# A change to a kernel

A Trainium2 kernel in raw Bass. Each change is traced through the code before it is run; then its result is given, and at the end why.

## The inputs

From the reference program:

~~~python
kernel_name = 'mk_decoder_postln_d2_seqx_r4_a55b09'
~~~

The reference program's inputs, by name, type and shape:

~~~text
x: float32 [4, 1024, 256]
ctx_1024: float32 [4, 77, 256]
L0_attn_rel_pos: float32 [1]
L0_attn_Wq: float32 [256, 256]
L0_attn_Wk: float32 [256, 256]
L0_attn_Wv: float32 [256, 256]
L0_attn_Wo: float32 [256, 256]
L0_xattn_W_out: float32 [256, 256]
L0_xattn_b_out: float32 [256]
L0_ffn_router_w: float32 [256, 64]
L0_ffn_router_b: float32 [64]
L0_ffn_w1: float32 [64, 256, 64]
L0_ffn_b1: float32 [64, 64]
L0_ffn_w2: float32 [64, 64, 256]
L0_ffn_b2: float32 [64, 256]
L0_ffn_sw1: float32 [2, 256, 512]
L0_ffn_sb1: float32 [2, 512]
L0_ffn_sw2: float32 [2, 512, 256]
L0_ffn_sb2: float32 [2, 256]
L1_attn_w_q: float32 [64, 256]
L1_attn_w_k: float32 [64, 256]
L1_attn_w_v: float32 [64, 256]
L1_attn_w_o: float32 [256, 64]
L1_attn_gate: float32 [1]
L1_attn_memory: float32 [64, 64]
L1_attn_memory_norm: float32 [64]
L1_xattn_W_q: float32 [256, 256]
L1_xattn_W_k: float32 [256, 256]
L1_xattn_W_v: float32 [256, 256]
L1_xattn_W_o: float32 [256, 256]
L1_xattn_b_o: float32 [256]
L1_ffn_router_w: float32 [8, 256]
L1_ffn_w_gate: float32 [8, 512, 256]
L1_ffn_w_up: float32 [8, 512, 256]
L1_ffn_w_down: float32 [8, 256, 512]
~~~

## The kernel

This version passes the check below. Parts that the changes do not touch are left out, as marked.

~~~python
from contextlib import ExitStack
import numpy as np
import concourse.bass as bass
from concourse import mybir
F32 = mybir.dt.float32
ALU = mybir.AluOpType
ACT = mybir.ActivationFunctionType
AX = mybir.AxisListType
P = 128
NB, SEQ, DM = 4, 1024, 256
NT = NB * SEQ
KC = DM // P
# ... lines 13 to 18 left out
STEPS = SEQ // P
LN_EPS = 1e-5
CLIP = 1e-6
E0, H0, HS, ES = 64, 64, 512, 2
E1, H1, K1 = 8, 512, 2
K0 = 8
R0 = 2 * P
PAIRS0 = (NT * K0 // R0 + E0) // 2
# ... lines 27 to 40 left out
def take(nc, sems, name):
    sems.append(nc.alloc_semaphore(name))
    return sems[-1]
class Step:
    def __init__(self, eng, sem):
        self.eng, self.sem, self.n = eng, sem, 0
    def __call__(self, ins):
        self.n += 1
        ins.then_inc(self.sem, 1)
        self.eng.wait_ge(self.sem, self.n)
# ... lines 51 to 68 left out
    ("sc", 1, 1), ("mix", 0, 1), ("wo", 0, 0),
    ("sc", 1, 2), ("pv", 1, 1), ("up", 0, 0),
    ("sc", 1, 3), ("wo", 0, 1), ("cwt", 2, 0), ("pv", 1, 2), ("wout", 1, 0), ("b2", 2, 0), ("b2", 2, 1),
    ("pv", 1, 3), ("wout", 1, 1), ("ln1", 0, 0),
]
SEQUENCE1 = [
    ("x1t", 2, 0), ("x1t", 2, 1), ("wout", 3, 0), ("wout", 3, 1), ("q", 2, 0), ("rank", 4, 0), ("q", 2, 1),
    ("ln2", 3, 0), ("put", 4, 0), ("lqk", 1, 0), ("mx", 2, 0), ("lv", 1, 0), ("sig", 1, 0), ("x2t", 3, 0),
    ("mx", 2, 1), ("x2t", 3, 1), ("kvt", 1, 0), ("rt", 3, 0), ("mx", 2, 2), ("tri", 1, 0), ("tri", 1, 1),
    ("mx", 2, 3), ("num", 1, 0), ("num", 1, 1), ("top", 3, 0), ("mt", 2, 0), ("up", 1, 0),
    ("sc", 2, 0), ("ct", 1, 0), ("x0t", 0, 0), ("x0t", 0, 1),
    ("sc", 2, 1), ("wo", 1, 0), ("wo", 1, 1), ("pv", 2, 0),
# ... lines 81 to 87 stand in the diff
    plan = Banks(prep_jobs + bank_jobs(order), {"wide": ["w"], "narrow": [0, 1, 2, 3]})
    score_scale = 1.0 if first else float(XD) ** -0.5
    E = experts
    R, K = (R0, K0) if first else (R1, K1)
    TS = NB * P
    with ExitStack() as ctx:
        def sb(name, shape, dt=F32):
            return ctx.enter_context(nc.sbuf_tensor(f"{name}_{layer}", shape, dt))
        def sem(name):
            return take(nc, sems, f"{name}_{layer}")
        wide = ctx.enter_context(nc.psum_tensor(f"wide_{layer}", [P, 4, 512], F32))
        psum = {k: ctx.enter_context(nc.psum_tensor(f"bank{k}_{layer}", [P, 512], F32)) for k in range(4)}
        psum["w"] = wide
        ident = sb("ident", [P, P])
# ... lines 102 to 119 left out
        z2 = [sb("z2", [P, NB, DM])]
# ... lines 121 to 135 left out
        before = sb("before", [P, P])
# ... lines 137 to 144 left out
        counts = sb("counts", [P, NB + 1, E])
        place = sb("place", [P, NB, E])
        slot = sb("slot", [P, NB, K])
        if first:
            xt = sb("xt", [P, 2, KC, TS])
            wqk = sb("wqk", [P, KC, 2 * DM])
            wv = sb("wv", [P, KC, DM])
            wo = sb("wo", [P, KC, DM])
            scale_qk = sb("scale_qk", [P, 4, P])
            decay_s = sb("decay_s", [P, 2])
            block_mask = sb("block_mask", [P, P])
            state_mask = sb("state_mask", [P, 2, 4, RD])
            router_b = sb("router_b", [P, E])
            b2 = sb("b2", [E, DM])
            sb2 = sb("sb2", [P, 2, DM])
            qk = sb("qk", [P, 4, TS])
# ... lines 161 to 167 stand in the diff
            state = sb("state", [P, NB, 2, 4, RD])
            ot = sb("ot", [P, KC, TS])
            x2s = sb("x2s", [P, NB, DM])
            rest = sb("rest", [P, NB, E])
            cw = sb("cw", [P, NB, E])
            cwt = sb("cwt", [E, TS])
            qt = x1t
        else:
            xt = sb("xt", [P, KC, TS])
            wlin = sb("wlin", [P, KC, 3, MEM])
            wo = sb("wo", [P, DM])
# ... lines 179 to 203 left out
            placed = sb("placed", [P, NB, K1, E])
# ... lines 205 to 221 left out
        sent_rows = [sem(f"sent_rows{k}") for k in range(1 if first else 2)]
        mask_done = sem("mask_done")
        slot_done = sem("slot_done")
        scattered = [sem(f"scattered{k}") for k in range(3 if first else 2)]
        if first:
            cw_done = sem("cw_done")
            sent_cols = sem("sent_cols")
            sent_place, sent_cw = sem("sent_place"), sem("sent_cw")
            blank = [sem(f"blank{i}") for i in range(STEPS)]
# ... lines 231 to 234 left out
        def filled(eng, job):
            k, use = plan.place[job]
            eng.wait_ge(full[k], use + 1)
            return psum[k]
        def emptied(eng, job):
            k, use = plan.place[job]
            eng.wait_ge(free[k], use + 1)
# ... lines 242 to 245 left out
        def blanks(i):
            most = [(NB * P * K0 * (n + 1) // R0 + E - 1) // 8 + 1 for n in range(STEPS)]
            return range(most[i - 1] if i else 0, most[i])
        def clearing(n):
            if n < 3:
                return [(0, at) for at in blanks(0)[(n * 10 + 2) // 3:((n + 1) * 10 + 2) // 3]]
            return [(n - 2, at) for at in blanks(n - 2)] if n - 2 < STEPS else []
        loads = [(ident[:], d["ident"]), (head_mask[:], d["head_mask"]), (causal[:], d["causal"]),
# ... lines 254 to 256 left out
        if first:
            loads += [(wqk[:, :, 0:DM], col(d["wq"])), (wqk[:, :, DM:], col(d["wk"])), (wv[:], col(d["wv"])),
                      (wo[:], col(d["wo"])), (scale_qk[:, 0:2], d["decay_q"]), (decay_s[:], d["decay_s"]),
                      (block_mask[:], d["block_mask"]),
                      (router_b[:], d["router_b"].broadcast_to([P, E])), (b2[:], d["b2"]),
                      (sb2[:], d["sb2"]),
                      (ctx_rows, d["ctx"].rearrange("b k n -> k b n"))]
        else:
            loads += [(wlin[:, :, 0], col(d["wq1"])), (wlin[:, :, 1], col(d["wk1"])), (wlin[:, :, 2], col(d["wv1"])),
                      (wq[:], col(d["wq"])), (wk[:], col(d["wk"])), (wv[:], col(d["wv"])),
                      (mem_norm[:], d["mem_norm_rows"]), (gate[:], d["gate"]), (iota[:], d["iota"])]
            for h in range(2):
                rows_h = slice(h * MEM, (h + 1) * MEM)
                loads += [(wo[rows_h], d["wo1"]), (memory[rows_h, 0:MEM], d["memory"]),
# ... lines 271 to 277 stand in the diff
                span = slice(i * P, (i + 1) * P)
                sp.dma_start(x[:, i % 2], src[:, span, :].rearrange("b s n -> s b n")).then_inc(x_in[i % 2], 16)
            def load_t(i):
                span = slice(i * P, (i + 1) * P)
                if first:
                    for b in range(NB):
                        sp.dma_start(xt[:, i % 2, :, b * P:(b + 1) * P],
                                     src_t[b, :, span].rearrange("(c p) n -> p c n", p=P)).then_inc(xt_in[i % 2], 16)
            load(0)
            load_t(0)
            for dst_ap, src_ap in loads:
                sp.dma_start(dst_ap, src_ap).then_inc(consts, 16)
# ... lines 290 to 295 left out
            for n in range(STEPS + 3):
                i = n - 2 if first else n - 3
                if first:
                    for k, at in clearing(n):
                        sp.dma_start(lists[at * 8 * R0:(at + 1) * 8 * R0, :].rearrange("(p t) n -> p t n", p=P),
                                     zero[:].unsqueeze(1).broadcast_to([P, 8 * R0 // P, DM])).then_inc(blank[k], 16)
# ... lines 302 to 306 left out
                if first and 1 <= i <= STEPS:
                    sp.wait_ge(slot_done, i)
                    sp.dma_start(route[i - 1, 0], place[:].rearrange("p b e -> p (b e)")).then_inc(sent_place, 16)
                if 0 <= i < STEPS:
                    span = slice(i * P, (i + 1) * P)
                    if first:
                        emptied(sp, ("x2t", i, 0))
                        emptied(sp, ("x2t", i, 1))
                        for b in range(NB):
                            at = b * SEQ + i * P
                            sp.dma_start(dst_t[:, at:at + P].rearrange("(c p) n -> p c n", p=P),
                                         x2t[:, :, b * P:(b + 1) * P]).then_inc(sent_cols, 16)
                        sp.wait_ge(cw_done, i + 1)
                        sp.dma_start(route[i, 1], cw[:].rearrange("p b e -> p (b e)")).then_inc(sent_cw, 16)
                        emptied(sp, ("b2", i, 0))
                        emptied(sp, ("b2", i, 1))
                        sp.dma_start(out_rows[span], x2s[:]).then_inc(sent_rows[0], 16)
                    else:
                        sp.wait_ge(x2_done, NB * (i + 1))
                        sp.dma_start(out_rows[span], x2[:, i % 2]).then_inc(sent_rows[i % 2], 16)
# ... lines 327 to 334 left out
            for k, done in enumerate(sent_rows):
                sp.wait_ge(done, 16 * len(range(k, STEPS, len(sent_rows))))
            if first:
                sp.wait_ge(sent_cols, 64 * STEPS)
                sp.wait_ge(sent_place, 16 * STEPS)
                sp.wait_ge(sent_cw, 16 * STEPS)
        @block.gpsimd
        def _(pool):
# ... lines 343 to 363 left out
            for stage, i, part_no in order:
# ... lines 365 to 373 left out
                if stage == "put" and first and i < STEPS - 1:
                    pool.wait_ge(slot_done, i + 1)
                    pool.wait_ge(blank[i], 16 * len(blanks(i)))
                    for b in range(NB):
                        for k in range(0, 5) if part_no == 0 else range(5, K0):
                            pool.indirect_dma_start(
                                out=lists, out_offset=bass.IndirectOffsetOnAxis(ap=slots[:, b, i, k:k + 1], axis=0),
                                in_=z2[i % 3][:, b, :], in_offset=None).then_inc(scattered[i % 3], 16)
                if stage == "put" and not first:
                    pool.wait_ge(slot_done, i + 1)
                    for b in range(NB):
                        for k in range(K1):
                            pool.indirect_dma_start(
                                out=lists, out_offset=bass.IndirectOffsetOnAxis(ap=slots[:, b, i, k:k + 1], axis=0),
                                in_=x2[:, i % 2, b, :], in_offset=None).then_inc(scattered[i % 2], 16)
            if not first:
# ... lines 390 to 397 stand in the diff
            def move(out, in_, job):
                empties(nc.scalar.activation(out, in_, ACT.Copy), job)
            if not first:
                act.wait_ge(consts, 16 * len(loads))
                nc.scalar.activation(small[:, 0:1], gate[:], ACT.Exp, scale=-1.0).then_inc(gate_exp, 1)
            for job in order:
                stage, i, p = job
                pair = slice(2 * p, 2 * p + 2)
                if stage in ("v", "kt"):
                    ps = filled(act, job)
                    move((v if stage == "v" else kr)[:, pair], ps[:].rearrange("p (b n) -> p b n", b=2), job)
                if stage == "mix":
                    ps = filled(act, job)
                    move(ot[:, :, p * 2 * P:(p + 1) * 2 * P], ps[:].rearrange("p (c n) -> p c n", c=KC), job)
                if stage in ("x0t", "x1t", "x2t"):
                    out = {"x0t": xt, "x1t": x1t, "x2t": x2t}[stage]
                    ps = filled(act, job)
                    if stage == "x2t" and first and i:
                        act.wait_ge(sent_cols, 64 * i)
# ... lines 417 to 451 left out
                if stage == "ln2":
                    act.wait_ge(rstd[1], i + 1)
                    if not first and i >= 2:
                        act.wait_ge(scattered[i % 2], 16 * NB * K1 * (i // 2))
                        act.wait_ge(sent_rows[i % 2], 16 * (i // 2))
                    for b in range(NB):
                        nc.scalar.activation(z2[i % 3][:, b] if first else x2[:, i % 2, b], z2[i % len(z2)][:, b], ACT.Identity,
                                             bias=rs[:, 1, 3, b:b + 1], scale=rs[:, 1, 1, b:b + 1])\
                            .then_inc(x2_done, 1)
        @block.vector
        def _(dve):
# ... lines 463 to 494 left out
            make(nc.vector.tensor_reduce(sel_at[:], ident[:].rearrange("p (r n) -> p n r", r=4)[:, 0:4], AX.X, ALU.add))
# ... lines 496 to 498 left out
            make(nc.vector.memset(counts[:], 0.0))
# ... lines 500 to 537 left out
            for job in order:
# ... lines 539 to 598 left out
                if stage == "wout":
                    dve.wait_ge(x1b_done, i + 1)
                    ago = 3 if first else 1
                    if i >= ago:
                        dve.wait_ge(x2_done, NB * (i + 1 - ago))
                        if first:
                            emptied(dve, ("b2", i - ago, 1))
                            filled(dve, ("x2t", i - ago, 1))
                            dve.wait_ge(scattered[i % 3], 16 * NB * K0 * (i // 3))
                    norm_sums(1, job, z2[i % ago], x1b[:, i % ahead])
# ... lines 609 to 642 left out
                if stage == "top" and first:
# ... lines 644 to 648 left out
                    if i:
                        dve.wait_ge(sent_cw, 16 * i)
                    nc.vector.tensor_tensor(cw[:], rest[:], tsum[:, 1].unsqueeze(2).broadcast_to([P, NB, E]),
                                            ALU.mult).then_inc(cw_done, 1)
                    for b in range(NB):
                        ins = nc.vector.tensor_tensor(counts[:, b + 1], counts[:, b], chosen[:, b], ALU.add)
                        if b < NB - 1:
                            step(ins)
                    ins.then_inc(mask_done, 1)
                if stage == "top" and not first:
# ... lines 659 to 668 left out
                    for b in range(NB):
                        ins = nc.vector.tensor_tensor(counts[:, b + 1], counts[:, b], chosen[:, b], ALU.add)
                        if b < NB - 1:
                            step(ins)
                    ins.then_inc(mask_done, 1)
                if stage == "rank":
# ... lines 675 to 690 left out
                    if first and i:
                        dve.wait_ge(sent_place, 16 * i)
# ... lines 693 to 698 left out
                    step(nc.vector.tensor_tensor(base[:], base[:], book[:, 1], ALU.add))
                    step(nc.vector.tensor_tensor(late[:], late[:], book[:, 2].unsqueeze(1)
                                                 .broadcast_to([P, NB, E]), ALU.mult))
                    step(nc.vector.tensor_tensor(place[:], place[:], late[:], ALU.add))
                    if first:
                        step(nc.vector.tensor_tensor(place[:], place[:], chosen[:], ALU.mult))
                        for b in range(NB):
                            ins = nc.vector.max(slot[:, b], place[:, b])
                        step(ins)
                    else:
                        step(nc.vector.tensor_tensor(placed[:], hot[:],
# ... lines 710 to 717 stand in the diff
                        dve.wait_ge(sent_rows[0], 16 * i)
                    pair = slice(2 * p, 2 * p + 2)
                    empties(nc.vector.tensor_tensor(x2s[:, pair], ps[:].rearrange("p (b n) -> p b n", b=2),
                                                    z2[i % 3][:, pair], ALU.add), job)
        @block.tensor
        def _(pe):
            mm, tr = nc.tensor.matmul, nc.tensor.transpose
            def take_bank(job):
                k, use = plan.place[job]
                if use:
                    pe.wait_ge(free[k], use)
# ... lines 729 to 749 left out
            for job in order:
# ... lines 751 to 770 left out
                if stage == "kt":
                    for a in range(2, 4):
                        emptied(pe, ("qk", i, a))
                    for bb in range(2):
                        for c in range(KC):
                            ins = tr(out[:, (bb * KC + c) * P:(bb * KC + c + 1) * P], qk[:, 2 + c, toks(2 * p + bb)],
                                     ident[:])
# ... lines 778 to 824 left out
                if stage in ("x0t", "x1t", "x2t"):
# ... lines 826 to 829 left out
                    for bb in range(2):
                        b = 2 * p + bb
                        of = x[:, i % 2, b] if stage != "x2t" else z2[i % 3][:, b] if first else x2[:, i % 2, b]
                        for c in range(KC):
                            ins = tr(out[:, (bb * KC + c) * P:(bb * KC + c + 1) * P], of[:, c * P:(c + 1) * P], ident[:])
# ... lines 835 to 847 left out
                if stage == "kvt":
                    pe.wait_ge(sig_done, i + 1)
                    emptied(pe, ("lv", i, 0))
                    for n, of in enumerate((sig[:, 1, 0], sig[:, 1, 1], vt[:, 0:P], vt[:, P:])):
                        ins = tr(out[:, n * P:(n + 1) * P], of, ident[:])
# ... lines 853 to 885 left out
                if stage == "ct":
                    pe.wait_ge(comb_done, 2 * (i + 1))
                    for b in range(2):
                        ins = tr(out[:, b * P:(b + 1) * P], comb[:, 2 * b:2 * b + 2].rearrange("p b n -> p (b n)"),
                                 ident[:])
# ... lines 891 to 917 left out
                if stage == "mt":
                    emptied(pe, ("mx", i, NB - 1))
                    for b in range(NB):
                        ins = tr(out[:, toks(b)], peak[:, b], ident[:])
# ... lines 922 to 961 left out
                if stage == "rank":
                    pe.wait_ge(mask_done, i + 1)
                    mm(out[:, 0:NB * E], before[:], chosen[:].rearrange("p b e -> p (b e)"), start=True, stop=False)
                    ins = mm(out[:, 0:NB * E], ones_sq[:], counts[:, 0:NB].rearrange("p b e -> p (b e)"), start=False,
                             stop=True)
                    ins = mm(out[:, NB * E:(NB + 2) * E].rearrange("p (a e) -> p a e", a=2), ones_sq[:],
                             counts[:, 0::NB], start=True, stop=True)
                    fills(ins, job)
                if stage == "cwt":
                    pe.wait_ge(cw_done, i + 1)
                    for b in range(NB):
                        ins = tr(out[0:E, toks(b)], cw[:, b], ident[:])
                    fills(ins, job)
                if stage == "b2":
                    emptied(pe, ("cwt", i, 0))
# ... lines 977 to 982 stand in the diff
def feed_order():
    begun = (PAGES_OF_STEP[0] + 1) // 2
    order, unit, eighth = [], [0], [0]
    def units(n):
        for _ in range(n):
            if unit[0] <= TOTAL:
                order.append(("unit", unit[0]))
                if unit[0] and unit[0] % UNITS == 0:
                    order.append(("base", unit[0] // UNITS - 1))
                unit[0] += 1
    def sums(n):
        for _ in range(n):
            if eighth[0] < STEPS * K0 and ("base", eighth[0] // K0) in order:
                order.append(("sum", eighth[0]))
                if eighth[0] >= K0 and eighth[0] % K0 == 4:
                    order.append(("norm", eighth[0] // K0 - 1))
# ... lines 999 to 1003 left out
            order.append(("weigh", j - 1))
        if j < begun:
            units(1 if j % 6 == 5 else 0)
        else:
            units((j - begun + 1) * 3 // 4 - (j - begun) * 3 // 4)
        if j >= begun + 2:
            sums(1)
    while unit[0] <= TOTAL:
        units(1)
        sums(1)
    sums(STEPS * K0)
# ... lines 1015 to 1021 stand in the diff
    with ExitStack() as ctx:
        def sb(name, shape, dt=F32):
            return ctx.enter_context(nc.sbuf_tensor(f"e_{name}", shape, dt))
        def sem(name):
            return take(nc, sems, f"e_{name}")
        def bank(name):
            return ctx.enter_context(nc.psum_tensor(f"e_{name}", [P, 512], F32))
        xp = [bank(f"xp{h}") for h in range(2)]
        hp = bank("hp")
        yp = [bank(f"yp{h}") for h in range(2)]
        sp_h = bank("sp_h")
        sp_y = [bank(f"sp_y{k}") for k in range(2)]
        picked = spare[:, 0:NG * NB * DM].rearrange("p (g b n) -> p g b n", g=NG, b=NB)
        acc = [spare[:, n:n + NB * DM].rearrange("p (b n) -> p b n", b=NB) for n in (4096, 5120, 7168)]
        same = last_x2.rearrange("p b n -> p (b n)").rearrange("p (b k e) -> p b k e", b=2, k=K0)
        ident = sb("ident", [P, P])
        routed = sb("routed", [P, 2, 2, NB * E0])
        slots_f = sb("slots_f", [P, NB, STEPS, K0])
        tile_no = sb("tile_no", [P, NB * K1])
        w2 = sb("w2", [P, E0, DM + 1])
        b1 = sb("b1", [P, 2, E0 // 2])
# ... lines 1043 to 1049 left out
        w1s = sb("w1s", [P, NW, 2, KC, H0])
# ... lines 1051 to 1053 left out
        passed = y[:].rearrange("p a b c n -> p (a b c n)")[:, 0:2 * STEPS * E0].rearrange("p (h n) -> p h n", h=2)
        sw1 = sb("sw1", [P, KC, ES * HS])
        sw2 = sb("sw2", [P, UNITS, DM])
        sb1 = sb("sb1", [P, UNITS])
# ... lines 1058 to 1064 left out
        w2_in = sem("w2_in")
# ... lines 1066 to 1077 left out
        acc_first = [sem(f"acc_first{k}") for k in range(NA)]
        acc_in = [sem(f"acc_in{k}") for k in range(NA)]
# ... lines 1080 to 1083 left out
        weighed = sem("weighed")
        routed_in = [sem(f"routed_in{k}") for k in range(2)]
        stats_done, mv_done, ve_done, rstd = sem("stats_done"), sem("mv_done"), sem("ve_done"), sem("rstd")
        out_done = sem("out_done")
        stored = [sem(f"stored{k}") for k in range(NA)]
        ready = sem("ready")
        loads = [(sw1[:, :, e * HS:(e + 1) * HS], d["sw1"][e].rearrange("(c p) n -> p c n", p=P)) for e in range(ES)]
        loads += [(sw2[:], d["sw2"].rearrange("e (c p) n -> p (e c) n", p=P)), (sb1[:], d["sb1"])]
        loads2 = [(ident[:], d["ident"]), (tile_no[:], d["tile_no"].rearrange("p b k -> p (b k)"))]
        for h in range(2):
            for q in range(2):
                loads2.append((b1[h * H0:(h + 1) * H0, q], d["b1"][q * H0:(q + 1) * H0, :]))
# ... lines 1096 to 1102 stand in the diff
        def _(sp):
            def load_shared(s):
                for b in range(NB):
                    at = b * SEQ + s * P
                    sp.dma_start(sx[:, s % 2, :, b * P:(b + 1) * P],
                                 src_t[:, at:at + P].rearrange("(c p) n -> p c n", p=P)).then_inc(sx_in[s % 2], 16)
            def load_pair(j):
                if j >= NX:
                    for h in range(2):
                        sp.wait_ge(x_full[h], j - NX + 1)
                for h in range(2):
                    sp.dma_start(x[:, j % NX, h], rows_of(lists, 2 * j + h)).then_inc(x_in[j % NX], 16)
            def store_pair(j):
# ... lines 1116 to 1136 stand in the diff
            for kind, n in order:
                if kind == "pair":
                    if n + NX < PAIRS:
                        load_pair(n + NX)
                    if n:
                        store_pair(n - 1)
                if kind == "weigh" and n % 6 == 0 and n // 6 + 1 < STEPS:
                    sp.wait_ge(weighed, n)
                    load_route(n // 6 + 1)
                if kind == "unit" and n and n % UNITS == 0 and shared < STEPS:
                    sp.wait_ge(sh_full, n)
                    load_shared(shared)
                    shared += 1
            store_pair(PAIRS - 1)
            for n in range(NY):
# ... lines 1152 to 1162 stand in the diff
            def scale(s):
                pool.wait_ge(mv_done, s + 1)
                nc.gpsimd.tensor_tensor(mv[:, s % 2, :, 2], mv[:, s % 2, :, 1], eps[:], ALU.add).then_inc(ve_done, 1)
                pool.wait_ge(ve_done, s + 1)
                nc.gpsimd.tensor_tensor(mv[:, s % 2, :, 3], mv[:, s % 2, :, 2], half[:], ALU.pow).then_inc(rstd, 1)
            def store(s):
                pool.wait_ge(out_done, s + 1)
                pool.dma_start(out_by_step[s * P:(s + 1) * P], acc[s % NA]).then_inc(stored[s % NA], 16)
            def load_base(s):
                pool.wait_ge(stored[s % NA], 16 * (s // NA))
                pool.dma_start(acc[s % NA], by_step[s * P:(s + 1) * P]).then_inc(acc_in[s % NA], 16)
            for c in range(STEPS * K0):
                s, k = c // K0, c % K0
# ... lines 1176 to 1182 left out
                if s >= 2 and k == 3 and s - 2 + NA < STEPS:
                    load_base(s - 2 + NA)
# ... lines 1185 to 1194 left out
            for k in range(NA):
                pool.wait_ge(stored[k], 16 * len(range(k, STEPS, NA)))
        def turn_out(move, eng, h, j):
            eng.wait_ge(x_full[h], j + 1)
            move(xt[:, j % 2, h].rearrange("p c (t n) -> p t c n", t=2),
                 xp[h][:].rearrange("p (t c n) -> p t c n", t=2, c=KC)).then_inc(xt_done[h], 1)
        @block.scalar
        def _(act):
            def move(out, in_):
                return nc.scalar.activation(out, in_, ACT.Copy)
            def rows_out(j):
                if j >= NY:
                    act.wait_ge(sent[j % NY], 32 * (j // NY))
# ... lines 1208 to 1213 stand in the diff
                    act.wait_ge(sh_full, n + 1)
                    nc.scalar.activation(sh[:, n % 2], sp_h[:], ACT.Silu, bias=sb1[:, n % UNITS:n % UNITS + 1])\
                        .then_inc(sh_done, 1)
                if kind == "pair":
                    if n == 0:
                        turn_out(move, act, 1, 0)
                    if n + 1 < PAIRS:
                        turn_out(move, act, 1, n + 1)
                    act.wait_ge(h_full, n + 1)
                    act.wait_ge(staged, 4 * (n + 1))
                    nc.scalar.activation(ht[:, n % 2], hp[:, 0:R0], ACT.Silu, bias=w2s[:, n % NW, DM:DM + 1])\
# ... lines 1225 to 1229 left out
        @block.vector
        def _(dve):
            step = [0]
            def work(ins):
                step[0] += 1
                ins.then_inc(plan, 1)
                dve.wait_ge(plan, step[0])
            def stage(j):
                if j >= NW:
                    dve.wait_ge(y_full, 2 * (j - NW) + 2)
                for h in range(2):
                    lanes = slice(h * H0, (h + 1) * H0)
                    e = dve.value_load(plan_i[0:1, j, h:h + 1], min_val=0, max_val=E0 - 1)
                    nc.vector.tensor_copy(w1s[:, j % NW, h], w1[:, :, bass.ds(e * H0, H0)]).then_inc(staged, 1)
# ... lines 1244 to 1249 stand in the diff
            work(nc.vector.tensor_scalar(number[:, 1:2], tile_no[:, 0:1], 2.0, 1.0, ALU.mult, ALU.add))
            ends = page_ends[:].rearrange("p s e -> p (s e)")
            for h in range(2):
                ins = nc.vector.tensor_scalar(passed[:, h], ends, number[:, h:h + 1], None, ALU.is_le)
            work(ins)
            work(nc.vector.tensor_reduce(sums[:], passed, AX.X, ALU.add))
            work(nc.vector.tensor_copy(of_page_i[:, 0], sums[:]))
            work(nc.vector.tensor_scalar(of_page_i[:, 1], of_page_i[:, 0], E0 - 1, None, ALU.bitwise_and))
            work(nc.vector.tensor_copy(of_page[:], of_page_i[:, 1]))
            dve.wait_ge(turned, 1)
            work(nc.vector.tensor_copy(plan_i[:], hp[0:1, 0:2 * P].rearrange("p (h n) -> p n h", h=2)))
            assert step[0] == PLANNED, step
            def begin():
                dve.wait_ge(w2_in, 32)
                nc.vector.tensor_copy(w2[:].rearrange("p (g q) n -> p q g n", q=2)[:, :, :, DM], b1[:]).then_inc(plan, 1)
                dve.wait_ge(plan, PLANNED + 1)
                dve.wait_ge(w_in, 16)
                stage(0)
                turn_out(nc.vector.tensor_copy, dve, 0, 0)
            for kind, n in order:
# ... lines 1270 to 1275 left out
                if kind == "weigh":
# ... lines 1277 to 1281 left out
                    else:
                        dve.wait_ge(put, 16 * NB * K0)
                    if n % 6 == 0:
                        dve.wait_ge(routed_in[s % 2], 16 * (s // 2 + 1))
                    if part == 0:
                        ins = nc.vector.tensor_tensor(same, place.unsqueeze(2).broadcast_to([P, 2, K0, E0]),
                                                      slots_f[:, pair, s].unsqueeze(3).broadcast_to([P, 2, K0, E0]),
                                                      ALU.is_equal)
                    elif part == 1:
                        ins = nc.vector.tensor_tensor(same, same, cw.unsqueeze(2).broadcast_to([P, 2, K0, E0]), ALU.mult)
# ... lines 1292 to 1294 left out
                if kind == "base":
                    dve.wait_ge(acc_in[n % NA] if n >= NA else acc_first[n], 16 * max(n // NA, 1))
                    dve.wait_ge(sy_full, n + 1)
                    for k in range(2):
                        pair = slice(2 * k, 2 * k + 2)
                        ins = nc.vector.tensor_tensor(acc[n % NA][:, pair], sp_y[k][:].rearrange("p (b n) -> p b n", b=2),
                                                      acc[n % NA][:, pair], ALU.add)
                    ins.then_inc(sy_used, 1)
                if kind == "sum":
                    s, k = n // K0, n % K0
# ... lines 1305 to 1310 left out
                    for b in range(NB):
                        ins = nc.vector.scalar_tensor_tensor(out=acc[s % NA][:, b], in0=picked[:, n % NG, b],
                                                             scalar=weights[:, b, s, k:k + 1], in1=acc[s % NA][:, b],
                                                             op0=ALU.mult, op1=ALU.add)
                    ins.then_inc(summed, 1)
                    if k == K0 - 1:
# ... lines 1317 to 1319 left out
                        for b in range(NB):
                            ins = nc.vector.bn_stats(stats[:, b], acc[s % NA][:, b])
# ... lines 1322 to 1328 left out
                if kind == "norm":
                    dve.wait_ge(rstd, n + 1)
                    for b in range(NB):
                        ins = nc.vector.tensor_scalar(acc[n % NA][:, b], acc[n % NA][:, b], mv[:, n % 2, b, 0:1],
                                                      mv[:, n % 2, b, 3:4], ALU.subtract, ALU.mult)
                    ins.then_inc(out_done, 1)
        @block.tensor
        def _(pe):
            mm, tr = nc.tensor.matmul, nc.tensor.transpose
            def rows_in(j):
                pe.wait_ge(x_in[j % NX], 32 * (j // NX + 1))
                for h in range(2):
                    if j:
                        pe.wait_ge(xt_done[h], j)
                    for t in range(2):
                        for c in range(KC):
                            ins = tr(xp[h][:, (t * KC + c) * P:(t * KC + c + 1) * P],
                                     x[:, j % NX, h, t, c * P:(c + 1) * P], ident[:])
                    ins.then_inc(x_full[h], 1)
            def inward(j):
# ... lines 1349 to 1353 left out
                for c in range(KC):
                    for h in range(2):
                        ins = mm(hp[h * H0:(h + 1) * H0, 0:R0], w1s[:, j % NW, h, c], xt[:, j % 2, h, c],
                                 start=c == 0, stop=c == KC - 1)
                ins.then_inc(h_full, 1)
            def outward(j):
                pe.wait_ge(h_done, j + 1)
                for t in range(2):
                    for h in range(2):
                        lanes = slice(h * H0, (h + 1) * H0)
# ... lines 1364 to 1369 left out
            def shared_in(n):
# ... lines 1371 to 1373 left out
                if n:
                    pe.wait_ge(sh_done, n)
                for c in range(KC):
                    ins = mm(sp_h[:], sw1[:, c, u * P:(u + 1) * P], sx[:, s % 2, c], start=c == 0, stop=c == KC - 1)
                ins.then_inc(sh_full, 1)
            def shared_out(n):
                s, u = n // UNITS, n % UNITS
                pe.wait_ge(sh_done, n + 1)
                if u == 0 and s:
                    pe.wait_ge(sy_used, s)
                for b in range(NB):
                    ins = mm(sp_y[b // 2][:, b % 2 * DM:(b % 2 + 1) * DM], sh[:, n % 2, b * P:(b + 1) * P], sw2[:, u],
# ... lines 1386 to 1391 stand in the diff
                ins = tr(hp[0:1, h * P:(h + 1) * P], of_page[:, h:h + 1], ident[:])
            ins.then_inc(turned, 1)
            pe.wait_ge(consts, 16 * len(loads))
            for kind, n in order:
                if kind == "unit":
                    if n < TOTAL:
                        shared_in(n)
                    if n:
                        shared_out(n - 1)
                if kind == "pair":
                    if n == 0:
                        pe.wait_ge(plan, PLANNED)
# ... lines 1404 to 1435 left out
def gated_phase(nc, sems, d, wg, wu, w_in, lists, page_ends, results, slots, weights, src, dst):
    HC = H1 // P
    I32 = mybir.dt.int32
    NX, NY, NG, NA, NW = 3, 3, 4, 3, 3
    UNITS1 = STEPS * NB
    order = gated_order()
    with ExitStack() as ctx:
        def sb(name, shape, dt=F32):
            return ctx.enter_context(nc.sbuf_tensor(f"d_{name}", shape, dt))
        def sem(name):
            return take(nc, sems, f"d_{name}")
        def bank(name):
            return ctx.enter_context(nc.psum_tensor(f"d_{name}", [P, 512], F32))
# ... lines 1449 to 1451 left out
        ident = sb("ident", [P, P])
        tile_no = sb("tile_no", [P, NB * K1])
# ... lines 1454 to 1465 left out
        acc = sb("acc", [P, NA, NB, DM])
# ... lines 1467 to 1480 left out
        acc_in = [sem(f"acc_in{k}") for k in range(NA)]
# ... lines 1482 to 1485 left out
        out_done, stored = sem("out_done"), [sem(f"stored{k}") for k in range(NA)]
        loads = [(ident[:], d["ident"]), (tile_no[:], d["tile_no"].rearrange("p b k -> p (b k)"))]
        PLANNED = 6
        by_step = src.rearrange("(b s) n -> s b n", b=NB)
        block = ctx.enter_context(nc.Block())
        def page(dram, T):
            return dram[T * R1:(T + 1) * R1, :]
        @block.sync
        def _(sp):
# ... lines 1495 to 1498 left out
            def load_base(s):
                if s >= NA:
                    sp.wait_ge(stored[s % NA], 16 * NB * (s // NA))
                sp.dma_start(acc[:, s % NA], by_step[s * P:(s + 1) * P]).then_inc(acc_in[s % NA], 16)
# ... lines 1503 to 1510 left out
            for s in range(NA):
                load_base(s)
            for kind, n in order:
# ... lines 1514 to 1520 left out
                if kind == "out":
                    s, b = n // NB, n % NB
                    if b == 1 and s and s - 1 + NA < STEPS:
                        load_base(s - 1 + NA)
                    sp.wait_ge(out_done, n + 1)
                    at = b * SEQ + s * P
                    sp.dma_start(dst[at:at + P, :], acc[:, s % NA, b]).then_inc(stored[s % NA], 16)
            for k in range(NA):
                sp.wait_ge(stored[k], 16 * NB * len(range(k, STEPS, NA)))
            for k in range(NY):
                sp.wait_ge(sent[k], 16 * len(range(k, PAGES1, NY)))
        @block.gpsimd
# ... lines 1533 to 1559 left out
        @block.scalar
# ... lines 1561 to 1573 left out
        @block.vector
        def _(dve):
# ... lines 1576 to 1582 left out
            work(nc.vector.tensor_scalar(passed[:], page_ends[:].rearrange("p s e -> p (s e)"), tile_no[:, 0:1], None,
# ... lines 1584 to 1602 left out
            dve.wait_ge(w_in, 48)
            stage(0)
            for kind, n in order:
# ... lines 1606 to 1617 left out
                if kind == "sum":
                    s, b = n // NB, n % NB
                    sum_of = acc[:, s % NA, b]
                    if b == 0:
                        dve.wait_ge(acc_in[s % NA], 16 * (s // NA + 1))
# ... lines 1623 to 1633 left out
                if kind == "norm":
                    s, b = n // NB, n % NB
                    dve.wait_ge(rstd, n + 1)
                    nc.vector.tensor_scalar(acc[:, s % NA, b], acc[:, s % NA, b], mv[:, n % 4, 0:1], mv[:, n % 4, 3:4],
                                            ALU.subtract, ALU.mult).then_inc(out_done, 1)
        @block.tensor
        def _(pe):
            mm, tr = nc.tensor.matmul, nc.tensor.transpose
            wd_flat = wd[:].rearrange("p a n -> p (a n)")
            def rows_in(T):
# ... lines 1644 to 1646 left out
                for c in range(KC):
                    ins = tr(xp[:, c * P:(c + 1) * P], x[:, T % NX, c * P:(c + 1) * P], ident[:])
# ... lines 1649 to 1675 left out
            tr(hp[0:1, 0:P], of_page[:], ident[:]).then_inc(turned, 1)
# ... lines 1677 to 1685 left out
def decoder(nc, a, out):
    def scratch(name, shape):
        return nc.dram_tensor(name, shape, F32, kind="Internal").ap()
    res1, res1_t = scratch("res1", [NT, DM]), scratch("res1_t", [DM, NT])
    lists0, results0 = scratch("lists0", [ROWS0, DM]), scratch("results0", [ROWS0, DM])
    mid = scratch("mid", [NT, DM])
    route0 = scratch("route0", [STEPS, 2, P, NB * E0])
    res2 = scratch("res2", [NT, DM])
    layer0 = {k: a[k] for k in ("ident", "head_mask", "causal", "ctx_t", "ctx", "decay_q", "decay_s", "block_mask", "before",
                                "ones_sq")}
    layer0.update(wq=a["L0_wq"], wk=a["L0_wk"], wv=a["L0_wv"], wo=a["L0_wo"], wout=a["L0_wout"], bout=a["L0_bout"],
                  router=a["L0_router"], router_b=a["L0_router_b"], b2=a["L0_b2"], sb2=a["L0_sb2"])
    layer1 = {k: a[k] for k in ("ident", "head_mask", "ctx_t", "causal", "iota", "before", "ones_sq")}
    layer1.update(wq1=a["L1_mq"], wk1=a["L1_mk"], wv1=a["L1_mv"], wo1=a["L1_mo"], gate=a["L1_gate"],
                  memory=a["L1_memory"], mem_norm=a["L1_norm"], mem_norm_rows=a["L1_norm_rows"],
                  wq=a["L1_wq"], wk=a["L1_wk"], wv=a["L1_wv"], wout=a["L1_wout"], bout=a["L1_bout"],
                  router=a["L1_router"])
    with ExitStack() as ctx:
        big = ctx.enter_context(nc.sbuf_tensor("big", [P, 4 * 4096], F32))
        sems = []
        def end_phase():
            nc.clear_and_free_semaphores(sems)
            nc.all_engine_barrier()
            sems.clear()
        w_in = ctx.enter_context(nc.semaphore("w_in"))
        page_ends0 = ctx.enter_context(nc.sbuf_tensor("page_ends0", [P, STEPS, E0], F32))
        slots0 = ctx.enter_context(nc.sbuf_tensor("slots0", [P, NB, STEPS, K0], mybir.dt.uint32))
        weights0 = ctx.enter_context(nc.sbuf_tensor("weights0", [P, NB, STEPS, K0], F32))
        page_ends1 = ctx.enter_context(nc.sbuf_tensor("page_ends1", [P, STEPS, E1], F32))
        slots1 = ctx.enter_context(nc.sbuf_tensor("slots1", [P, NB, STEPS, K1], mybir.dt.uint32))
        weights1 = ctx.enter_context(nc.sbuf_tensor("weights1", [P, NB, STEPS, K1], F32))
        halves = [big[:, n * 8192:(n + 1) * 8192] for n in range(2)]
        as_cols = [t.rearrange("p (c n) -> p c n", c=KC) for t in halves]
        def load_layer0(sp):
            sp.dma_start(as_cols[0], a["L0_w1"].rearrange("(c p) n -> p c n", p=P)).then_inc(w_in, 16)
# ... lines 1721 to 1733 stand in the diff
        end_phase()
        gated_phase(nc, sems, dict(wd=a["L1_wd"], ident=a["ident"], tile_no=a["dest"]), as_cols[0], as_cols[1], w_in,
                    lists0, page_ends1, results0, slots1, weights1, res2, out)
def shape_constants():
    gamma = 1.0 - 2.0 ** (-5.0 - np.arange(RH))
    at = np.arange(P)
    diff = at[None, :] - at[:, None]
    table = np.where(diff >= 0, gamma[:, None, None] ** np.maximum(diff, 0), 0.0) * RD ** -0.5
    return {
        "ident": np.eye(P),
        "head_mask": at[:, None] // XD == np.arange(P // XD)[None, :],
# ... lines 1745 to 1755 left out
        "tile_no": np.broadcast_to(np.arange(ROWS1), (P, ROWS1)),
        "dest": at[:, None, None] + np.arange(NB)[None, :, None] * SEQ + np.arange(K1)[None, None, :] * NT,
# ... lines 1758 to 1760 left out
def kernel(**inputs):
# ... lines 1762 to 1764 left out
    laid = {
        "x": t["x"], "x_t": t["x"].transpose(0, 2, 1), "ctx": t["ctx_1024"], "ctx_t": t["ctx_1024"].transpose(0, 2, 1),
        "L0_wq": t["L0_attn_Wq"], "L0_wk": t["L0_attn_Wk"], "L0_wv": t["L0_attn_Wv"], "L0_wo": t["L0_attn_Wo"],
        "L0_wout": t["L0_xattn_W_out"].T, "L0_bout": np.broadcast_to(t["L0_xattn_b_out"], (P, DM)),
        "L0_router": t["L0_ffn_router_w"], "L0_router_b": t["L0_ffn_router_b"].reshape(1, E0),
        "L0_w1": t["L0_ffn_w1"].transpose(1, 0, 2).reshape(DM, E0 * H0),
        "L0_b1": t["L0_ffn_b1"].reshape(E0 // 2, P).T,
        "L0_w2": t["L0_ffn_w2"].reshape(E0 * H0, DM), "L0_b2": t["L0_ffn_b2"],
        "L0_sw1": t["L0_ffn_sw1"], "L0_sb1": t["L0_ffn_sb1"].reshape(ES * HS // P, P).T,
        "L0_sw2": t["L0_ffn_sw2"], "L0_sb2": np.broadcast_to(t["L0_ffn_sb2"], (P, ES, DM)),
# ... lines 1775 to 1795 left out
~~~

## The check

Each version is built for the chip and then run in the instruction-level simulator with its race detector on. The run must end, and the outputs must be finite and agree with the reference within bounds. A version can fail by a data race, a semaphore race, a deadlock, NaN or inf, wrong values, a read of memory that it has not written, or a refusal by the build. The simulator fills memory that was never written with NaN and refuses most reads of bytes that still belong to an earlier tile.

## Change 1, to the kernel above

~~~diff
--- before.py
+++ after.py
@@ -81,7 +81,7 @@
     ("sc", 2, 2), ("ln1", 1, 0), ("pv", 2, 1), ("sc", 2, 3), ("pv", 2, 2), ("pv", 2, 3),
 ]
 def attention_phase(nc, sems, layer, d, src, src_t, dst, dst_t, experts, prefetch, lists, slots, weights, page_ends,
-                    spare=None, route=None):
+                    spare=None, route=None, block=None):
     first = layer == 0
     order = steady(SEQUENCE0 if first else SEQUENCE1)
     prep_jobs = [] if first else [(("key", b, 0), "narrow") for b in range(NB)]
@@ -161,7 +161,7 @@
             v = sb("v", [P, NB, DM])
             kr = sb("kr", [P, NB, DM])
             prob = spare[:, 0:4096].rearrange("p (h n) -> p h n", h=2)
-            z2 += [spare[:, n:n + 1024].rearrange("p (b n) -> p b n", b=NB) for n in (6144, 7168)]
+            z2 = [spare[:, n:n + 1024].rearrange("p (b n) -> p b n", b=NB) for n in (7168, 6144)] + z2
             zero = sb("zero", [P, DM])
             ctx_rows = prob[0:CTX, 0, 0:NB * DM].rearrange("k (b n) -> k b n", b=NB)
             total = sb("total", [P, NB, 2, RD])
@@ -271,7 +271,8 @@
                           (memory[rows_h, MEM:], d["mem_norm"])]
         READY = 31
         POOL_READY = 5 if first else 2
-        block = ctx.enter_context(nc.Block())
+        if block is None:
+            block = ctx.enter_context(nc.Block())
         @block.sync
         def _(sp):
             def load(i):
@@ -390,8 +391,6 @@
                 for k in range(2):
                     pool.wait_ge(scattered[k], 16 * NB * K1 * len(range(k, STEPS, 2)))
             else:
-                for k in range(3):
-                    pool.wait_ge(scattered[k], 16 * NB * K0 * len(range(k, STEPS - 1, 3)))
                 pool.wait_ge(blank[STEPS - 1], 16 * len(blanks(STEPS - 1)))
         @block.scalar
         def _(act):
@@ -710,8 +709,9 @@
                                                      place[:].unsqueeze(2).broadcast_to([P, NB, K1, E]), ALU.mult))
                         step(nc.vector.tensor_reduce(slot[:], placed[:], AX.X, ALU.add))
                     nc.vector.tensor_copy(slots[:, :, i, :], slot[:]).then_inc(slot_done, 1)
-                    dve.wait_ge(mask_done, i + 1)
-                    step(nc.vector.tensor_copy(counts[:, 0], counts[:, NB]))
+                    if i + 1 < STEPS:
+                        dve.wait_ge(mask_done, i + 1)
+                        step(nc.vector.tensor_copy(counts[:, 0], counts[:, NB]))
                 if stage == "b2":
                     ps = filled(dve, job)
                     if i:
@@ -977,6 +977,12 @@
                     for bb in range(2):
                         ins = mm(out[:, bb * DM:(bb + 1) * DM], cwt[:, toks(2 * p + bb)], b2[:], start=True, stop=True)
                     fills(ins, job)
+        if first:
+            put_of = [(scattered[k], 16 * NB * K0 * len(range(k, STEPS - 1, 3))) for k in range(3)]
+            over = [(sent_rows[0], 16 * STEPS), (sent_cols, 64 * STEPS), (sent_place, 16 * STEPS),
+                    (sent_cw, 16 * STEPS), (slot_done, STEPS), put_of[2]]
+            over += [(blank[k], 16 * len(blanks(k))) for k in range(STEPS)]
+            return over, put_of[:2], (slot_done, STEPS)
 UNITS = ES * HS // P
 TOTAL = STEPS * UNITS
 PAGES_OF_STEP = [(NB * P * K0 * (s + 1)) // R0 + E0 - 1 for s in range(STEPS)]
@@ -1015,7 +1021,7 @@
     order.append(("norm", STEPS - 1))
     return order
 def feed_phase(nc, sems, d, w1, w_in, lists, page_ends, results, slots, weights, last_x2, last_slots, src, src_t, dst,
-               spare, route):
+               spare, route, block, over, put_before, placed):
     I32 = mybir.dt.int32
     PAIRS, NX, NW, NY, NG, NA = PAIRS0, 3, 3, 2, 4, 3
     order = feed_order()
@@ -1096,7 +1102,9 @@
         PLANNED = 8
         by_step = src.rearrange("(b s) n -> s b n", b=NB)
         out_by_step = dst.rearrange("(b s) n -> s b n", b=NB)
-        block = ctx.enter_context(nc.Block())
+        def begin_here(eng):
+            for of_before, count in over:
+                eng.wait_ge(of_before, count)
         def rows_of(dram, at):
             return dram[at * R0:(at + 1) * R0, :].rearrange("(p t) n -> p t n", t=2)
         @block.sync
@@ -1116,21 +1124,29 @@
                 for h in range(2):
                     sp.wait_ge(y_done[h], j + 1)
                     sp.dma_start(rows_of(results, 2 * j + h), y[:, j % NY, h]).then_inc(sent[j % NY], 16)
+            def load_acc(s):
+                sp.dma_start(acc[s], by_step[s * P:(s + 1) * P]).then_inc(acc_first[s], 16)
+            def load_w2(h):
+                sp.dma_start(w2[h * H0:(h + 1) * H0, :, 0:DM], d["w2"].rearrange("(e p) n -> p e n", p=H0))\
+                    .then_inc(w2_in, 16)
+            begin_here(sp)
             load_shared(0)
             for a, b in loads:
                 sp.dma_start(a, b).then_inc(consts, 16)
             for a, b in loads2:
                 sp.dma_start(a, b).then_inc(consts2, 16)
-            for s in range(NA):
-                sp.dma_start(acc[s], by_step[s * P:(s + 1) * P]).then_inc(acc_first[s], 16)
+            load_w2(0)
             load_shared(1)
-            for h in range(2):
-                sp.dma_start(w2[h * H0:(h + 1) * H0, :, 0:DM], d["w2"].rearrange("(e p) n -> p e n", p=H0))\
-                    .then_inc(w2_in, 16)
+            for s in range(2):
+                load_acc(s)
+            load_w2(1)
             def load_route(s):
                 sp.dma_start(routed[:, s % 2], route[s].rearrange("a p n -> p a n")).then_inc(routed_in[s % 2], 16)
             load_route(0)
             shared = 2
+            for of_before, count in put_before:
+                sp.wait_ge(of_before, count)
+            load_acc(2)
             sp.wait_ge(put, 16 * NB * K0)
             for j in range(NX):
                 load_pair(j)
@@ -1152,11 +1168,14 @@
                 sp.wait_ge(sent[n], 32 * len(range(n, PAIRS, NY)))
         @block.gpsimd
         def _(pool):
+            of_last, count = placed
+            pool.wait_ge(of_last, count)
             for b in range(NB):
                 for k in range(K0):
                     pool.indirect_dma_start(
                         out=lists, out_offset=bass.IndirectOffsetOnAxis(ap=last_slots[:, b, k:k + 1], axis=0),
                         in_=last_x2[:, b, :], in_offset=None).then_inc(put, 16)
+            begin_here(pool)
             nc.gpsimd.memset(half[:], -0.5)
             nc.gpsimd.memset(eps[:], LN_EPS).then_inc(ready, 1)
             pool.wait_ge(ready, 1)
@@ -1208,6 +1227,7 @@
                 for h in range(2):
                     act.wait_ge(y_full, 2 * j + h + 1)
                     move(y[:, j % NY, h], yp[h][:].rearrange("p (t n) -> p t n", t=2)).then_inc(y_done[h], 1)
+            begin_here(act)
             act.wait_ge(consts, 16 * len(loads))
             for kind, n in order:
                 if kind == "unit" and n < TOTAL:
@@ -1244,6 +1264,7 @@
                     nc.vector.tensor_copy(w2s[lanes, j % NW],
                                           w2[lanes].rearrange("p e n -> p (e n)")[:, bass.ds(e * (DM + 1), DM + 1)])\
                         .then_inc(staged, 1)
+            begin_here(dve)
             work(nc.vector.tensor_copy(slots_f[:], slots[:]))
             dve.wait_ge(consts2, 16 * len(loads2))
             nc.vector.tensor_scalar(number[:, 0:1], tile_no[:, 0:1], 2.0, None, ALU.mult)
@@ -1386,6 +1407,7 @@
                              start=u == 0 and b % 2 == 0, stop=u == UNITS - 1, skip_group_check=True)
                 if u == UNITS - 1:
                     ins.then_inc(sy_full, 1)
+            begin_here(pe)
             pe.wait_ge(consts2, 16 * len(loads2))
             pe.wait_ge(plan, PLANNED - 1)
             for h in range(2):
@@ -1721,13 +1743,14 @@
         def load_layer1(sp):
             for t, name in zip(as_cols, ("L1_wg", "L1_wu")):
                 sp.dma_start(t, a[name].rearrange("(c p) n -> p c n", p=P)).then_inc(w_in, 16)
-        attention_phase(nc, sems, 0, layer0, a["x"], a["x_t"], res1, res1_t, E0, load_layer0, lists0, slots0, weights0,
-                        page_ends0, halves[1], route0)
-        end_phase()
-        last_x2 = halves[1][:, 6144:7168].rearrange("p (b n) -> p b n", b=NB)
-        feed_phase(nc, sems, dict(w2=a["L0_w2"], b1=a["L0_b1"], ident=a["ident"], tile_no=a["dest"], sw1=a["L0_sw1"],
-                                  sw2=a["L0_sw2"], sb1=a["L0_sb1"]), as_cols[0], w_in, lists0, page_ends0, results0,
-                   slots0, weights0, last_x2, slots0[:, :, STEPS - 1], res1, res1_t, mid, halves[1], route0)
+        with nc.Block() as block:
+            over, put_before, placed = attention_phase(nc, sems, 0, layer0, a["x"], a["x_t"], res1, res1_t, E0, load_layer0, lists0, slots0, weights0,
+                            page_ends0, halves[1], route0, block)
+            last_x2 = halves[1][:, 6144:7168].rearrange("p (b n) -> p b n", b=NB)
+            feed_phase(nc, sems, dict(w2=a["L0_w2"], b1=a["L0_b1"], ident=a["ident"], tile_no=a["dest"], sw1=a["L0_sw1"],
+                                      sw2=a["L0_sw2"], sb1=a["L0_sb1"]), as_cols[0], w_in, lists0, page_ends0, results0,
+                       slots0, weights0, last_x2, slots0[:, :, STEPS - 1], res1, res1_t, mid, halves[1], route0,
+                       block, over, put_before, placed)
         end_phase()
         attention_phase(nc, sems, 1, layer1, mid.rearrange("(b s) n -> b s n", b=NB), None, res2, None, E1, load_layer1,
                         lists0, slots1, weights1, page_ends1)
~~~

### Trace

1. The hunks in diff order:
   - `attention_phase` gains `block=None`.
   - The `z2` list becomes [spare 7168, spare 6144, sb].
   - `nc.Block()` is entered only when none is passed.
   - Pool's final waits on `scattered[0..2]` go, for layer 0.
   - The carry copy of `counts` is skipped at the last step.
   - `over`, `put_before` and `placed` are returned.
   - `feed_phase` takes them with the block and loses its own `nc.Block()`. `begin_here` waits on `over`.
   - sp's prologue is reordered: `load_w2(0)`, `load_shared(1)`, acc 0 and 1, `load_w2(1)`, route 0, then `put_before`, then acc 2.
   - Pool waits on `placed`, issues the last put, then runs `begin_here`.
   - act, dve and pe run `begin_here` first.
   - `decoder` wraps both phases in one Block and drops the `end_phase()` between them.

2. Order of `z2`. Before, the list was [sb, 6144, 7168]; now it is [7168, 6144, sb]. Step 7 uses 7 % 3 = 1, so its rows sit at 6144, and `last_x2 = halves[1][:, 6144:7168]` matches. Steps 0, 3, 6 use 7168 and steps 2, 5 use the sb tensor. All printed users index by `i % 3`, `i % ago` with ago 3, or `i % len(z2)`, so they move together. At step 0 `wout` writes spare 7168:8192, while `prob` and `ctx_rows` stay below 4096, so the printed tenants do not overlap. Users of 4096:6144 in attention, if any, are not printed.

3. The attention tensors are freed at the end of their ExitStack, so feed tensors may land on the same bytes with no barrier between. Are the outgoing DMAs all covered?
   - `x2s` is read under `sent_rows[0]`: eight DMAs, 128 = `16 * STEPS`.
   - `x2t` is read under `sent_cols`: 4 per step, 512 = `64 * STEPS`.
   - `place` is sent for i = 1..8, and n reaches 10 so i reaches 8; 128.
   - `cw` is sent for i = 0..7; 128.
   - `zero` is read by the blank DMAs, all eight semaphores of which are in `over`.
   - The sb `z2` is read by puts 2 and 5: 2 * 16 * 4 * 8 = 1024, and `put_of[2]` uses `len(range(2, 7, 3))` = 2.

   Each total is the full count, which the Trainium skill's DMA page requires before data counts as landed or read.

4. Can the blank counts be reached? most[0] = 79 // 8 + 1 = 10, most[1] = 12, most[7] = 191 // 8 + 1 = 24. `clearing(0..2)` takes slices 0:4, 4:7, 7:10; n = 3 gives blanks(1), n = 9 gives blanks(7), n = 10 gives none. Each blank semaphore therefore gets exactly 16 * len. These are issued by sp before its own `begin_here`, so sp does not wait on itself.

5. Puts 0 and 1. Their sources are spare 7168 (steps 0, 3, 6) and spare 6144 (steps 1, 4), outside the freed memory. acc[2] is at 7168, and sp waits for `put_before` (1536 and 1024) before `load_acc(2)`. acc[0] and acc[1] at 4096 and 5120 touch neither. At 6144, step 7's `wout` already waits `scattered[1]` for 512 * 2 = 1024, so step 7 did not overwrite live data. `same` aliases `last_x2`; dve writes it after `dve.wait_ge(put, 16 * NB * K0)` on the printed branch, and the other branch condition sits in left-out lines that the diff does not alter.

6. Compute instructions left over from attention. Could dve still write freed memory after `over` is met? The carry copy stood after `slot_done`, with a mask wait before it. At i = 7 it is now skipped, so `slot_done` at 8 ends the rank work, and nobody reads the carried row again. The other late dve work is `b2` at step 7; sp waits `emptied(sp, ("b2", 7, 0))` and part 1 before the last `out_rows` DMA, so `sent_rows[0]` at 128 covers it. ScalarE's `x2t` is covered by `emptied` before `sent_cols`. Its `cwt` move, if on that engine, precedes pe's b2 through `emptied(pe, ("cwt", i, 0))`. A state update for a step 8, if one exists, would precede step 7's later work on the same engine; the Trainium skill gives strict FIFO queues for ScalarE and VectorE and in-order completion for matmuls. The lines themselves are left out.

7. PSUM. All eight banks are reused by `xp`, `hp`, `yp`, `sp_h`, `sp_y`. Among the last fills are rank 7, drained before `slot_done`, cwt 7, drained before b2, and b2 7 and x2t 7, drained before the sends.

8. Pool's last put. `wait_ge(slot_done, 8)` covers the slots. Are the rows of x2 written? slot_done 8 follows pe's rank 7, `mask_done` 8, the routing from x2t 7, and that transpose of `z2[1]`, which needs ln2's output. The wait for it is in left-out lines 826 to 829, but the earlier in-loop puts rest on the same chain. Cleared rows: puts 0..6 waited `blank[0..6]` and the kept line waits `blank[7]`, so no zeroing lands after a put. Earlier puts may now be in flight beside this one. Ranks place each token-expert pair on its own row, and steps 0..6 already overlapped this way without a wait between adjacent steps, so this adds no shared row.

9. Who reads `lists`? sp's `load_pair` follows `over` (scattered 2, every blank), `put_before` (scattered 0 and 1) and `put`. All 8 steps are in. `res1` is read by `load_acc` and pool's `load_base` after `sent_rows`; `res1_t` after `sent_cols`; `route0` after place and cw. `results` is new in feed.

10. Deadlock? Every term of `over` comes from attention code, which stands ahead of all `begin_here` calls on every queue. Pool issues put before its `begin_here`, and sp waits put later. `w2_in` still reaches 32 from two `load_w2` calls; `acc_first[0..2]` each reach 16; `consts` and `consts2` are unchanged. dve's base for n = 2 waits on `acc_first[2]`, which, beyond sp's `begin_here`, needs only pool's earlier puts. No cycle appears.

11. Semaphores. Both phases' sets are now live together. The names differ (`_0` against `e_`). The printed ones number a few tens per phase, against the 256 of the Trainium skill's overview; the exact total cannot be formed. All DMA semaphores reach a waited final value before the clear, since sp waits the three scattered ones. Waits on final totals cannot be met by a subset of increments.

12. Build. Decorating each engine twice on one Block is new; the printed lines do not show the builder's handling. Sequential appending gives what steps 3 to 10 assume. Layer 1 passes no block and enters its own. `z2 = [...] + z2` keeps a list of three. `over`, `placed` and `block` clash with no printed feed name.

13. Weighing. No fault was found. The riskiest new access is a feed write onto freed attention bytes, especially those of the sb `z2` that puts 2 and 5 read; `put_of[2]` in `over` closes it. For acc[2] at 7168 the wait on `put_before` does. Remaining doubt lies in left-out dead-end work and the doubled use of the Block. The forecast is a pass.

Verdict before the run: it passes the check (chance of passing: 83 in 100).

### Result

The version passed the check.

## Why change 1 passed

A near version failed with a data race:

~~~text
RaceCondition: Single-core race (core 0)
READ(slots0) without proper synchronization with prior op WRITE(slots0) which is DVE instruction #719, but this READ is only synchronized with DVE instructions through #675.
Prior Instruction I-2899 : DVE TensorCopy wait:S[dve_step_0]>=263 out=[dt.uint32@slots0_set+56:[[256, 128], [64, 4], [1, 8]]] in=[dt.float32@slot_0_set:[[32, 128], [1, 32]]]  update:S[slot_done_0]++1
[cut]
~~~

From that version to this one:

~~~diff
--- before.py
+++ after.py
@@ -983,5 +983,5 @@
                     (sent_cw, 16 * STEPS), (slot_done, STEPS), put_of[2]]
             over += [(blank[k], 16 * len(blanks(k))) for k in range(STEPS)]
-            return over, put_of[:2]
+            return over, put_of[:2], (slot_done, STEPS)
 UNITS = ES * HS // P
 TOTAL = STEPS * UNITS
@@ -1022,5 +1022,5 @@
     return order
 def feed_phase(nc, sems, d, w1, w_in, lists, page_ends, results, slots, weights, last_x2, last_slots, src, src_t, dst,
-               spare, route, block, over, put_before):
+               spare, route, block, over, put_before, placed):
     I32 = mybir.dt.int32
     PAIRS, NX, NW, NY, NG, NA = PAIRS0, 3, 3, 2, 4, 3
@@ -1169,4 +1169,6 @@
         @block.gpsimd
         def _(pool):
+            of_last, count = placed
+            pool.wait_ge(of_last, count)
             for b in range(NB):
                 for k in range(K0):
@@ -1743,5 +1745,5 @@
                 sp.dma_start(t, a[name].rearrange("(c p) n -> p c n", p=P)).then_inc(w_in, 16)
         with nc.Block() as block:
-            over, put_before = attention_phase(nc, sems, 0, layer0, a["x"], a["x_t"], res1, res1_t, E0, load_layer0, lists0, slots0, weights0,
+            over, put_before, placed = attention_phase(nc, sems, 0, layer0, a["x"], a["x_t"], res1, res1_t, E0, load_layer0, lists0, slots0, weights0,
                             page_ends0, halves[1], route0, block)
             last_x2 = halves[1][:, 6144:7168].rearrange("p (b n) -> p b n", b=NB)
@@ -1749,5 +1751,5 @@
                                       sw2=a["L0_sw2"], sb1=a["L0_sb1"]), as_cols[0], w_in, lists0, page_ends0, results0,
                        slots0, weights0, last_x2, slots0[:, :, STEPS - 1], res1, res1_t, mid, halves[1], route0,
-                       block, over, put_before)
+                       block, over, put_before, placed)
         end_phase()
         attention_phase(nc, sems, 1, layer1, mid.rearrange("(b s) n -> b s n", b=NB), None, res2, None, E1, load_layer1,
~~~

The change puts both phases in one Block and drops the `end_phase()` between them, which ended in `nc.all_engine_barrier()`. That barrier had ordered DVE's last write of `slots0` before Pool's first feed instruction, the indirect DMA whose offsets are `last_slots[:, b, k:k + 1]`.

In this version `of_last, count = placed` and `pool.wait_ge(of_last, count)` take over: `placed` is `(slot_done, STEPS)`, and the `slots` copy carries `.then_inc(slot_done, 1)`, so a count of 8 means the copy of step 7 has completed. Pool's own in-loop put runs only under `i < STEPS - 1`, so its last printed wait on `slot_done` is for 7.

The near version lacks exactly this wait. Its message names DVE instruction #719, `I-2899`, a TensorCopy into `slots0_set+56` with `update:S[slot_done_0]++1`; offset 56 is 7 * `K0`, the slots of step 7. The read is ordered only through #675. The reader is not named; likely it is Pool's last put.

The other reused memory is held by `begin_here`, except that `load_acc(2)` at spare 7168 is held by `put_before`, and `same` over `last_x2` by DVE's wait on `put` (on the printed branch). The deciding rule, that with no barrier between them another engine's read needs a wait that covers the write's completion, comes from the code and the message; the skill's overview states that engines synchronise only through semaphores.

The trace in hindsight. Step 8 decided it: "`wait_ge(slot_done, 8)` covers the slots", the wait whose absence raced in the near version. It did not rank that access as the riskiest; step 13 chose freed attention bytes instead.

Recounted: most[0] = 10, most[1] = 12, most[7] = 24; scattered totals 1536, 1024 and 1024; sends 128, 512, 128, 128. All hold. 

Step 2 (users of 4096:6144 in attention, if any), step 5 (the other branch before `same`), step 6 (the `cwt` move, state update) and step 8 (lines 826 to 829) rested on left-out lines. Step 12 guessed how two sets of engine functions on one Block are built. The pass settles these for the simulator: the doubled Block builds, and no reused byte raced. On a chip: not run.

To carry over. When a barrier between two phases is replaced by semaphore waits, check for each engine the first instruction it issues in the new phase, including those placed before the common wait, and that a wait on that engine covers the last write of every operand, an indirect DMA's offsets included, and the last reads of every operand that it overwrites.
